# A change to a kernel

A Trainium2 kernel in raw Bass. Each change is traced through the code before it is run; then its result is given, and at the end why.

## The inputs

From the reference program:

~~~python
kernel_name = 'mk_gnn_preln_d2_gnn_r32_62fa8a'
~~~

The reference program's inputs, by name, type and shape:

~~~text
x: float32 [1250, 128]
src: int32 [20000]
dst: int32 [20000]
edge_attr_4: float32 [20000, 4]
L0_gnn_W: float32 [128, 128]
L0_gnn_b_W: float32 [128]
L0_gnn_a_src: float32 [128]
L0_gnn_a_dst: float32 [128]
L0_gnn_a_b: float32 [1]
L0_gnn_res_W: float32 [128, 128]
L0_gnn_res_b: float32 [128]
L0_gnn_Wi: float32 [384, 128]
L0_gnn_Wh_g: float32 [384, 128]
L0_gnn_bi: float32 [384]
L0_gnn_bh: float32 [384]
L1_gnn_W_edge: float32 [4, 128, 128]
L1_gnn_b_edge: float32 [4, 128]
L1_gnn_W_ih: float32 [384, 128]
L1_gnn_W_hh: float32 [384, 128]
L1_gnn_b_ih: float32 [384]
L1_gnn_b_hh: float32 [384]
~~~

## The kernel

This version passes the check below. Parts that the changes do not touch are left out, as marked.

~~~python
from contextlib import ExitStack
from collections import namedtuple
import numpy as np
import concourse.bass as bass
from concourse import mybir
ALU = mybir.AluOpType
ACT = mybir.ActivationFunctionType
AX = mybir.AxisListType
F32 = mybir.dt.float32
F16 = mybir.dt.float16
BF16 = mybir.dt.bfloat16
F8 = mybir.dt.float8e4
I32 = mybir.dt.int32
U16 = mybir.dt.uint16
P = 128
N = 1250
E = 20000
TYPES = 4
STEPS = 4
NT = -(-N // P)
NP = NT * P
LAST = N - (NT - 1) * P
ET = -(-E // P)
EFULL = E // P
EREST = E - EFULL * P
GROUP = 6
LANE_PARTS = 3
SIXTH = 10923
WIN = 64
NW = NP // WIN
ETP = -(-ET // GROUP) * GROUP
assert all((n * SIXTH) >> 16 == n // GROUP for n in range(2 * P))
SLOTS = NW * ETP
CELLS = NT * WIN
HALF = CELLS // 2
CH = 256
NCH = NP // CH
BASE = 16
SPLIT = 4096.0
UNIT = 512.0
LOW_NIBBLES = 0x0F0F
EARLY = 6
# ... lines 43 to 48 stand in the diff
def build(nc, x, src, dst, attr, W, b_W, a_src, a_dst, a_b, res_W, res_b, Wi, Wh_g, bi, bh,
          W_edge, b_edge, W_ih, W_hh, b_ih, b_hh, out):
    with ExitStack() as ctx:
        def sb(name, shape, dt):
            return ctx.enter_context(nc.sbuf_tensor(name, shape, dt))
# ... lines 54 to 57 left out
        def sems(tag, names):
            return namedtuple("Semaphores", names)(*(sem(tag + n) for n in names.split()))
        ident = sb("ident", [P, P], F32)
        diff = sb("diff", [P, P], F32)
        ones = sb("ones", [P, P], F32)
        iota = sb("iota", [P, CELLS], F16)
# ... lines 64 to 68 left out
        pick = sb("pick", [P, TYPES, TYPES], F16)
# ... lines 70 to 75 stand in the diff
        def carve(shape, dt, size):
            lo, n = used[0], size * int(np.prod(shape))
# ... lines 78 to 98 left out
        aS = carve([2, CH], F32, 4)
# ... lines 100 to 115 left out
        table = sb("table", [1, 3, NW], I32)
        fields = sb("fields", [P, 3, ETP], F32)
# ... lines 118 to 129 stand in the diff
            "p (a i n b) -> p a i n b", a=2, i=NT, b=2)
# ... lines 131 to 158 stand in the diff
        var_e = sb("var_e", [P, NT], F32)
# ... lines 160 to 167 stand in the diff
            "p (u l) -> p u l", u=GROUP)
        total = sb("total", [P, 2], F32)
        verdict = sb("verdict", [1, 2], F32)
        general = sb("general", [1, 1], I32)
        wn = sb("wn", [P, NWT, P], F32)
        wT = sb("wT", [P, NWT, P], F32)
        brow = sb("brow", [NB, P], F32)
        bcol = sb("bcol", [P, NB], F32)
# ... lines 176 to 178 left out
        big = ps("big", [P, 4, 512])
        small = ps("small", [P, 4, 512])
        psA, psB, psC, psD = (small[:, q] for q in range(4))
# ... lines 182 to 193 stand in the diff
        F = sems("f_", "ps out")
        V = sems("v_", "total total_ps verdict general")
        Z = sems("z_", "weights cells slot pair window counts sums kept biased zero nodes nodes_sb taken")
        block = ctx.enter_context(nc.Block())
        def fwin(f):
            return f.rearrange("p (i d) -> p i d", i=NT)
        def there(n):
            return not isinstance(n, int) or 0 <= n < NT
        def later(n, k=1):
            return not isinstance(n, int) or n >= k
# ... lines 204 to 207 left out
        def slow_tile(s, J, t):
            return NT + (s * NT + J) * TYPES + t
# ... lines 210 to 216 stand in the diff
            sp.wait_ge(C.pads, 4)
# ... lines 218 to 239 left out
        def _(pool):
# ... lines 241 to 250 left out
            g.iota(row_down[:], pattern=[[-P, 2]], base=2 * P, channel_multiplier=-1, **kw).then_inc(C.iota, 1)
            g.iota(iota[:], pattern=[[1, CELLS]], base=0, channel_multiplier=0, **kw).then_inc(C.iota, 1)
            g.memset(one_row[:], 1.0).then_inc(C.const, 1)
# ... lines 254 to 261 stand in the diff
                g.memset(pick[:, t, t:t + 1], UNIT).then_inc(C.const, 1)
            def window_cells(j, half):
                if later(j, 2):
# ... lines 265 to 307 stand in the diff
                    last = g.tensor_tensor(cell_w[:, half], fields[:, 2],
                                           base_w[:, bass.ds(2 * J + half, 1)].to_broadcast([P, ETP]), ALU.subtract)
                last.then_inc(Z.cells, 1)
            pool.wait_ge(V.general, 1)
            flag = pool.value_load(general[0:1, 0:1], min_val=0, max_val=1)
# ... lines 313 to 320 stand in the diff
                    with pool.Fori(0, NT) as J:
                        with pool.Fori(0, TYPES) as t:
                            slow_cells(slow_tile(s, J, t), J)
        @block.scalar
        def _(act):
# ... lines 326 to 343 left out
            def layernorm_relu(r, tiles=range(NT)):
                act.wait_ge(S0.norm, r + 1)
                for i in tiles:
                    last = a.activation(hn[:, i], xn[:, i], ACT.Relu, bias=nmr[:, i:i + 1],
                                        scale=rstd[:, i:i + 1])
                last.then_inc(S0.hn, 1)
            def evac(J, half):
                act.wait_ge(K.window, 2 * J + half + 1)
                if J > 0:
                    act.wait_ge(K.digits, J)
                o = packed[:].rearrange("p (i d) -> p i d", i=NT)[:, :, half * WIN:(half + 1) * WIN]
# ... lines 355 to 413 stand in the diff
                       ).then_inc(S0.w_sb, 1)
            act.wait_ge(S0.w_T, 1)
            a.copy(wT[:, 0:2], psD[:, 0:2 * P].rearrange("p (m o) -> p m o", o=P)).then_inc(S0.w_sb, 1)
            a.copy(bcol[:], psD[:, 2 * P:2 * P + NB]).then_inc(S0.bias_sb, 1)
            layernorm_relu(0)
            act.wait_ge(S0.h_T, 1)
            a.copy(hT[:], smallf[:, 0:NP]).then_inc(S0.h_sb, 1)
# ... lines 421 to 459 stand in the diff
                if not first:
# ... lines 461 to 463 left out
                a.activation(hnb[:, q], bank_n[:, CH:2 * CH], ACT.Identity, bias=gb[:, layer, 3:4],
                             scale=0.5).then_inc(G.rz, 1)
            def cell_new(g, q, first=False):
                act.wait_ge(G.vv, g + 1)
# ... lines 468 to 475 stand in the diff
                    cell_new(c, c % 2, c < 2)
            def slow_counts(n):
                act.wait_ge(Z.window, 2 * n + 3)
                o = count32.rearrange("p (i d) -> p i d", i=NT)
                for half in range(2):
                    last = a.copy(o[:, :, half * WIN:(half + 1) * WIN].rearrange("p (b i) d -> p b i d", b=2),
                                  big[:, 2 * half:2 * half + 2, 0:HALF].rearrange("p b (i d) -> p b i d", d=WIN))
                last.then_inc(Z.counts, 1)
# ... lines 484 to 503 stand in the diff
                a.activation(h16[0][:, tiles, 0], hn[:, tiles], ACT.Copy, scale=SPLIT).then_inc(T.init, 1)
            act.wait_ge(X.hT_ps, 1)
# ... lines 506 to 552 left out
        def _(dve):
            v = nc.vector
            n = [0]
            def link(ins):
                n[0] += 1
                ins.then_inc(S0.chain, 1)
# ... lines 559 to 564 stand in the diff
            link(v.tensor_scalar(tmp_i[:, 1], dst_r, WIN - 1, None, ALU.bitwise_and))
# ... lines 566 to 591 left out
            v.scalar_tensor_tensor(fields_r[:, 1], notb[:, 2], float(BASE ** 3 - BASE ** 2), fields_r[:, 1],
                                   ALU.mult, ALU.add).then_inc(S0.rows, 1)
# ... lines 594 to 600 stand in the diff
            link(v.tensor_tensor(rg_f[:, 1], up, rg_f[:, 0], ALU.subtract))
            link(v.tensor_scalar(rg_i[:, 0], rg_f[:, 1], GROUP - 1.0, float(SIXTH), ALU.add, ALU.mult))
# ... lines 603 to 648 left out
            def read_digits(n):
                dve.wait_ge(K.evac, 2 * n + 2)
                pk = packed[:].rearrange("p (i d) -> p i d", i=NT)
                v.tensor_scalar(nibbles[:, 0, :, n * P:(n + 1) * P], pk, LOW_NIBBLES, None, ALU.bitwise_and)
# ... lines 653 to 681 stand in the diff
                v.scalar_tensor_tensor(lmax_col[:], logit_col[:], SLOPE, logit_col[:], ALU.mult,
# ... lines 683 to 733 stand in the diff
                    dve.wait_ge(G.vv, g)
                v.scalar_tensor_tensor(uu, rz[:, q, 0], 1.0, hnb[:, q], ALU.add, ALU.mult).then_inc(G.uu, 1)
# ... lines 736 to 740 left out
            def cell_back(c, g, q):
# ... lines 742 to 745 left out
                v.scalar_tensor_tensor(ee, rz[:, q, 1], 1.0, dd, ALU.add, ALU.mult).then_inc(G.ee, 1)
                dve.wait_ge(G.ee, g + 1)
# ... lines 748 to 773 stand in the diff
                    if c > 1:
                        layer_sum(c - 2)
                cell_back(NCH - 1, NCH - 1, (NCH - 1) % 2)
                layer_sum(NCH - 2)
                layer_sum(NCH - 1)
            def slow_hots(n, kind):
                dve.wait_ge(Z.cells, n + 1)
                dve.sem_inc(Z.taken, 1)
                for half in range(2):
                    with dve.Fori(0, ETP // GROUP) as k:
                        for u in range(GROUP):
# ... lines 785 to 788 left out
                            v.tensor_scalar(lane_slot[:, u], iota[:, 0:P],
                                            fields[:, 0, bass.ds(GROUP * k + u, 1)], None,
                                            ALU.is_equal).then_inc(Z.pair, 1)
            dve.wait_ge(V.general, 1)
# ... lines 793 to 801 stand in the diff
                v.memset(by_type[:, TYPES * ETP:], 1.0).then_inc(Z.weights, 1)
# ... lines 803 to 821 stand in the diff
            last.then_inc(S0.stats, 1)
# ... lines 823 to 886 left out
        def _(pe):
# ... lines 888 to 903 left out
            def spans():
                for lo in range(0, NP, 512):
                    yield lo, min(NP, lo + 512)
# ... lines 907 to 920 left out
            for lo, hi in spans():
                last = mm(smallf[:, lo:hi], wT[:, W_GAT], hT[:, lo:hi], start=True, stop=True)
            last.then_inc(S0.WhT_ps, 1)
# ... lines 924 to 932 stand in the diff
            def window(j, half, tiles_of):
                if later(j, 2):
                    pe.wait_ge(K.evac, j - 1)
                for b in range(2):
                    mm(big[:, 2 * half + b, 0:HALF], zero16[:, 0:P], zero16[:], start=True, stop=False,
                       skip_group_check=True)
                first, tiles, ahead = tiles_of
                with pe.Fori(0, tiles, GROUP) as k:
# ... lines 941 to 943 left out
                    for u in range(0, GROUP, 2):
# ... lines 945 to 951 left out
                        last.then_inc(K.slot, 2)
                for b in range(2):
# ... lines 954 to 1003 stand in the diff
                for m in range(4):
# ... lines 1005 to 1032 stand in the diff
                bank_rz, bank_n = cell_banks(layer, q)
                r, z, nx, nh = bank_rz[:, 0:CH], bank_rz[:, CH:2 * CH], bank_n[:, 0:CH], bank_n[:, CH:2 * CH]
# ... lines 1035 to 1044 left out
                mm(z, wT[:, wx + 1], aS[:, q], start=False, stop=True, **kw).then_inc(G.gates, 1)
# ... lines 1046 to 1075 stand in the diff
                        nodes_turn(c - 2)
                nodes_turn(NCH - 2)
                nodes_turn(NCH - 1)
            def slow_window(n):
                for half in range(2):
                    pe.wait_ge(Z.counts, n + 1)
                    for b in range(2):
                        mm(big[:, 2 * half + b, 0:HALF], zero16[:, 0:P], zero16[:], start=True, stop=False,
                           skip_group_check=True)
                    with pe.Fori(0, ETP // GROUP) as k:
                        for u in range(GROUP):
# ... lines 1087 to 1091 left out
                            last.then_inc(Z.slot, 1)
                    for b in range(2):
# ... lines 1094 to 1099 stand in the diff
                aggregate(NT - 1)
                pe.wait_ge(S0.w_sb, 5)
                pe.sem_inc(Z.slot, GROUP)
                pe.sem_inc(Z.window, 1)
                pe.sem_inc(Z.counts, 1)
# ... lines 1105 to 1121 stand in the diff
            pe.wait_ge(G.vv, NCH)
# ... lines 1123 to 1260 left out
~~~

## The check

Each version is built for the chip and then run in the instruction-level simulator with its race detector on. The run must end, and the outputs must be finite and agree with the reference within bounds. A version can fail by a data race, a semaphore race, a deadlock, NaN or inf, wrong values, a read of memory that it has not written, or a refusal by the build. The simulator fills memory that was never written with NaN and refuses most reads of bytes that still belong to an earlier tile. The race detector takes semaphore waits and drains, with what follows from them, as order. Queue order serves between TensorE's matmuls and transposes, except in the row-tile case below; on another engine it does not order a compute instruction's write after an earlier compute instruction's read, whatever the distance. It also counts as data races, when nothing orders them, two engines on one PSUM bank and 32-partition quadrant, reads included; two matmuls from different row tiles of one tiling mode into one bank and quadrant; and two Pool instructions in which different Q7 cores both read or both write the same 16 partitions, the cores being counted from each operand's start partition. A wait on an engine's compute instruction covers its earlier compute instructions. Most reads of SBUF or PSUM bytes last written under another tensor's name are refused, padding included.

## Change 1, to the kernel above

~~~diff
--- before.py
+++ after.py
@@ -43,6 +43,7 @@
 SLOPE = 0.2
 EPS = 1e-5
 FAR = 1e30
+LOWEST = -1e20
 PAD_DST = 1 << 13
 W_GAT, W_RES, W_GI, W_GH, W_EDGE, W_IH, W_HH, NWT = 0, 1, 2, 5, 8, 12, 15, 18
 B_W, A_SRC, A_DST, B_RES, B_GI, B_GH, B_IH, B_HH, B_EDGE, NB = 0, 1, 2, 3, 4, 7, 10, 13, 16, 20
@@ -70,6 +71,8 @@
         eps = sb("eps", [P, NT], F32)
         power = sb("power", [P, NT], F32)
         few = sb("few", [P, 1], F32)
+        ident16 = sb("ident16", [P, P], F16)
+        a_rows = sb("a_rows", [P, P], F32)
         far = sb("far", [P, 1], F32)
         store = sb("store", [P, ETP * P], BF16)
         used = [0]
@@ -118,12 +121,11 @@
         cell_w = sb("cell_w", [P, 2, ETP], F32)
         cell_hot = sb("cell_hot", [P, GROUP, CELLS], BF16)
         packed = sb("packed", [P, NT * P], U16)
-        wide = sb("wide", [P, 2 * NT * P], F32)
+        wide = sb("wide", [P, NT * P + (TYPES + 1) * ETP], F32)
         pair_sum = sb("pair_sum", [P, NT * P], U16)
-        halves = wide[:, 0:NT * P].bitcast(U16).rearrange("p (u n) -> p u n", u=2)
-        count = sb("count", [P, 3, NT * P], F16)
+        count = sb("count", [P, NT * P], F32)
         count_sum = sb("count_sum", [P, NT], F32)
-        excess = wide[:, NT * P:NT * P + NT * P // 2].bitcast(BF16)
+        excess = sb("excess", [P, NT * P], BF16)
         excess_sum = sb("excess_sum", [P, NT], F32)
         nibbles = sb("nibbles", [P, 2, NT, NP], U16)
         A8 = nibbles[:].rearrange("p a i n -> p (a i n)").bitcast(F8).rearrange(
@@ -131,28 +133,24 @@
         deg = sb("deg", [TYPES, NP], F32)
         absent = sb("absent", [P, NT * P], F32)
         masked = absent
-        top = sb("top", [P, P], F32)
+        s_rows = sb("s_rows", [P, NT * P], F32)
         top_col = sb("top_col", [P, 1], F32)
         logit_col = sb("logit_col", [P, 1], F32)
         lmax_col = sb("lmax_col", [P, 1], F32)
         shift_col = sb("shift_col", [P, 2], F32)
-        diag = sb("diag", [P, 2, P], F32)
         exp_a = sb("exp_a", [P, NT * P], F32)
         exp_b = sb("exp_b", [P, NT * P], F32)
-        denom = sb("denom", [P, P], F32)
-        denom_r = sb("denom_r", [P, P], F32)
-        s_src = sb("s_src", [P, NT], F32)
-        s_neg = sb("s_neg", [P, NT], F32)
-        s_neg2 = sb("s_neg2", [P, NT], F32)
+        denom = sb("denom", [P, 1], F32)
+        denom_r = sb("denom_r", [P, 1], F32)
         s_dst = sb("s_dst", [P, NT], F32)
         ab_col = sb("ab_col", [P, 1], F32)
         xn = sb("xn", [P, NT, P], F32)
         hn = sb("hn", [P, NT, P], F32)
         hT = sb("hT", [P, NP], F32)
         WhT = sb("WhT", [P, NP], F32)
-        Wh = sb("Wh", [P, NT, P], F32)
-        attnT = sb("attnT", [P, NP], F32)
-        prob = WhT
+        Wh = sb("Wh", [P, NT, P + 1], F32)
+        attn = sb("attn", [P, NT, P], F32)
+        probT = WhT
         biasT = WhT
         stats = sb("stats", [P, NT, 6], F32)
         mv = sb("mv", [P, NT, 2], F32)
@@ -160,8 +158,8 @@
         rstd = sb("rstd", [P, NT], F32)
         nmr = sb("nmr", [P, NT], F32)
         count32 = wide[:, 0:NT * P]
-        assert 2 * NT * P >= NT * P + (TYPES + 1) * ETP
         by_type = wide[:, NT * P:NT * P + (TYPES + 1) * ETP]
+        pair_f8 = pair_sum[:].bitcast(F8).rearrange("p (i d b) -> p i d b", i=NT, b=2)
         spare = nibbles[:].rearrange("p a i n -> p (a i n)")
         sums = spare[:, 0:2 * TYPES * NP].bitcast(F32).rearrange("p (t n) -> p t n", t=TYPES)
         lane_slot = spare[:, 2 * TYPES * NP:2 * TYPES * NP + GROUP * P].bitcast(BF16).rearrange(
@@ -182,12 +180,12 @@
         smallf = small[:].rearrange("p b c -> p (b c)")
         bigf = big[:].rearrange("p b c -> p (b c)")
         L = sems("ld_", "attr src dst x w0 w1 w2 w3 w4 w5 w6 bias ab bedge out")
-        C = sems("c_", "iota pads const ident pool0 free")
+        C = sems("c_", "iota pads const ident ident16 pool0 free")
         S0 = sems("s0_", "chain rows ranks ranks_T best best_T table fields_T fields "
                   "w_T w_sb bias_sb hn stats var rstd norm lanes "
-                  "h_T h_sb WhT_ps WhT Wh_T Wh s_ps s_cols bias2_ps bias2")
-        K = sems("k_", "cellw taken pair slot window evac digits psum_ count excess absent masked top topT colmax "
-                 "logit lmax shift diag shiftrow gaps gap exps probs agg denom recip attn conv deg degsb counted")
+                  "h_T h_sb WhT_ps WhT Wh_T Wh a_rows s_ps s_rows s_dst bias2_ps bias2")
+        K = sems("k_", "cellw taken pair slot window evac digits conv countT absent counted excess rowmax logit "
+                 "lmax shift exps larger probs probT probsb agg denom recip attn deg degsb")
         G = sems("g_", "B_ps B_sb a_ps aS gates rz uu vv n dd ee h turn")
         T = sems("t_", "ps hi lo init init_lo")
         X = sems("x_", "ps sum stats hT_ps hT")
@@ -210,7 +208,13 @@
         def slow_edges(n, half, k, u):
             return (n * 2 + half) * ETP + k * GROUP + u
         def cell_banks(layer, q):
-            return (big[:, 2], big[:, 3]) if layer == 0 and q == 0 else (psC, psD)
+            if layer == 1:
+                return psC, psD
+            return ((big[:, 2], big[:, 3]), (psB, psC))[q]
+        def nodes_bank(c):
+            return psA[:, c % 2 * CH:(c % 2 + 1) * CH]
+        def degree_bank(n):
+            return big[0:TYPES, 2 + n // 4 % 2]
         @block.sync
         def _(sp):
             rest = EFULL - P
@@ -254,8 +258,9 @@
             g.memset(zero16[:], 0.0).then_inc(C.const, 1)
             g.memset(eps[:], EPS).then_inc(C.const, 1)
             g.memset(power[:], -0.5).then_inc(C.const, 1)
-            g.memset(few[:], 1.0 - TYPES * (BASE - 1)).then_inc(C.const, 1)
+            g.memset(few[:], 1.0 - BASE).then_inc(C.const, 1)
             g.memset(ones[:], 1.0).then_inc(C.const, 1)
+            g.memset(Wh[:, :, P:P + 1], 1.0).then_inc(C.const, 1)
             g.memset(pick[:], 0.0).then_inc(C.pool0, 1)
             pool.wait_ge(C.pool0, 1)
             for t in range(TYPES):
@@ -265,43 +270,15 @@
                     pool.wait_ge(K.window, j - 1)
                 g.tensor_tensor(cell_w[:, half], fields[:, 2],
                                 base_w[:, bass.ds(j, 1)].to_broadcast([P, ETP]), ALU.subtract).then_inc(K.cellw, 1)
-            def probabilities(n, counts):
-                pool.wait_ge(K.exps, n + 1)
-                if later(n):
-                    pool.wait_ge(K.agg, n)
-                g.tensor_tensor(prob[:], exp_a[:], counts, ALU.mult).then_inc(K.probs, 1)
-            def mask_scores(n):
-                pool.wait_ge(K.absent, n + 1)
-                g.tensor_tensor(fwin(masked[:]), s_src[:].unsqueeze(2).to_broadcast([P, NT, P]),
-                                fwin(absent[:]), ALU.subtract).then_inc(K.masked, 1)
             def norm_scale(r):
                 pool.wait_ge(S0.stats, r + 1)
                 g.tensor_tensor(var_e[:], mv[:, :, 1], eps[:], ALU.add).then_inc(S0.var, 1)
                 pool.wait_ge(S0.var, r + 1)
                 g.tensor_tensor(rstd[:], var_e[:], power[:], ALU.pow).then_inc(S0.rstd, 1)
-            def turn(J, r):
-                if there(J):
-                    window_cells(2 * J + 1, 1)
-                if there(J - 2):
-                    mask_scores(J - 2)
-                if there(J + 1):
-                    window_cells(2 * J + 2, 0)
-                if there(J - 3):
-                    probabilities(J - 3, count[:, r])
             norm_scale(0)
             pool.wait_ge(S0.fields, 2)
-            window_cells(0, 0)
-            for J in range(2):
-                turn(J, J)
-            pool.wait_ge(S0.s_cols, 3)
-            for J in range(2, 4):
-                turn(J, J % 3)
-            loops = (NT - 5) // 3
-            with pool.Fori(0, loops) as k:
-                for u in range(3):
-                    turn(3 * k + 4 + u, (1 + u) % 3)
-            for J in range(4 + 3 * loops, NT + 3):
-                turn(J, J % 3)
+            for j in range(NW):
+                window_cells(j, j % 2)
             def slow_cells(n, J):
                 pool.wait_ge(Z.window, 2 * n + 1)
                 for half in range(2):
@@ -313,8 +290,6 @@
             with pool.If(flag):
                 with pool.Fori(0, NT) as J:
                     slow_cells(J, J)
-                    mask_scores(NT + J)
-                    probabilities(NT + J, count32)
             norm_scale(1)
             with pool.If(flag):
                 with pool.Fori(0, STEPS) as s:
@@ -355,59 +330,54 @@
                 a.copy(o.rearrange("p (b i) d -> p b i d", b=2),
                        big[:, 2 * half:2 * half + 2, 0:HALF].rearrange("p b (i d) -> p b i d", d=WIN)
                        ).then_inc(K.evac, 1)
-            def count_all(n):
+            def absences(n):
+                act.wait_ge(K.countT, n + 1)
+                if later(n):
+                    act.wait_ge(K.exps, n)
+                a.activation(absent[:], smallf[:, 0:NP], ACT.Relu, bias=far[:, 0:1], scale=-FAR).then_inc(K.absent, 1)
+            def counts_out(n, total=None):
+                if later(n):
+                    act.wait_ge(K.probs, n)
+                a.activation(count[:], smallf[:, 0:NP], ACT.Copy, accum_out=total).then_inc(K.counted, 1)
+            def excesses(n):
+                act.wait_ge(K.counted, n + 1)
                 if n > 0:
                     act.wait_ge(K.excess, n)
-                a.activation(excess, count[:, n % 3], ACT.Copy,
-                             accum_out=count_sum[:, n:n + 1]).then_inc(K.counted, 1)
-            def absences(n, counts):
-                if later(n):
-                    act.wait_ge(K.top, n)
-                a.activation(absent[:], counts, ACT.Relu, bias=far[:, 0:1], scale=-FAR).then_inc(K.absent, 1)
-            def excesses(n):
-                act.wait_ge(K.counted, n + 1)
-                a.activation(excess, count[:, n % 3], ACT.Relu, bias=few[:, 0:1],
+                a.activation(excess[:], count[:], ACT.Relu, bias=few[:, 0:1],
                              accum_out=excess_sum[:, n:n + 1]).then_inc(K.excess, 1)
-            def diagonals(n):
+            def exponentials(n):
                 act.wait_ge(K.shift, n + 1)
                 if later(n):
-                    act.wait_ge(K.shiftrow, n)
-                a.activation(diag[:, 0], ident[:], ACT.Copy, scale=shift_col[:, 0:1])
-                a.activation(diag[:, 1], ident[:], ACT.Copy, scale=shift_col[:, 1:2]).then_inc(K.diag, 1)
-            def gaps(n):
-                act.wait_ge(K.shiftrow, n + 1)
+                    act.wait_ge(K.probT, n)
+                a.activation(exp_a[:], masked[:], ACT.Exp, bias=shift_col[:, 0:1])
+                a.activation(exp_b[:], masked[:], ACT.Exp, bias=shift_col[:, 1:2], scale=SLOPE).then_inc(K.exps, 1)
+            def probs_out(n):
+                act.wait_ge(K.probT, n + 1)
                 if later(n):
-                    act.wait_ge(K.probs, n)
-                    act.wait_ge(K.gap, n)
-                for i in range(NT):
-                    a.activation(exp_a[:, i * P:(i + 1) * P], psA[:, 0:P], ACT.Relu,
-                                 bias=s_neg[:, i:i + 1], scale=-1.0)
-                    last = a.activation(exp_b[:, i * P:(i + 1) * P], psA[:, P:2 * P], ACT.Relu,
-                                        bias=s_neg2[:, i:i + 1], scale=-1.0)
-                last.then_inc(K.gaps, 1)
-            def exponential(n):
-                act.wait_ge(K.gap, n + 1)
-                a.activation(exp_a[:], exp_a[:], ACT.Exp, scale=-1.0).then_inc(K.exps, 1)
-            def degrees(n):
-                act.wait_ge(K.deg, n + 1)
-                a.copy(deg[:, bass.ts(n, P)], psD[0:TYPES, 0:P]).then_inc(K.degsb, 1)
+                    act.wait_ge(K.agg, n)
+                a.copy(probT[:], smallf[:, 0:NP]).then_inc(K.probsb, 1)
+            def attn_out(n, J):
+                act.wait_ge(K.recip, n + 1)
+                a.activation(attn[:, bass.ds(J, 1)].rearrange("p a d -> p (a d)"), psD[:, 0:P], ACT.Copy,
+                             scale=denom_r[:, 0:1]).then_inc(K.attn, 1)
+            def degrees(lo, hi):
+                act.wait_ge(K.deg, hi)
+                a.copy(deg[:, lo * P:hi * P], degree_bank(lo)[:, 0:(hi - lo) * P]).then_inc(K.degsb, 1)
             def turn(J):
                 if there(J - 1):
                     evac(J - 1, 1)
+                if there(J - 3):
+                    probs_out(J - 3)
+                if there(J - 4):
+                    attn_out(J - 4, J - 4)
                 if there(J - 2):
-                    degrees(J - 2)
-                    act.wait_ge(K.count, J - 1)
-                    absences(J - 2, count[:, (J - 2) % 3])
-                if there(J - 3):
-                    gaps(J - 3)
+                    exponentials(J - 2)
                 if there(J):
                     evac(J, 0)
-                if there(J - 3):
-                    exponential(J - 3)
-                if there(J - 2):
-                    count_all(J - 2)
-                    excesses(J - 2)
-                    diagonals(J - 2)
+                if there(J - 1):
+                    absences(J - 1)
+                    counts_out(J - 1, count_sum[:, J - 1:J])
+                    excesses(J - 1)
             def weights(k):
                 act.wait_ge(S0.w_T, 2 + k)
                 a.copy(wT[:, 2 + 4 * k:6 + 4 * k], big[:, k % 2].rearrange("p (m o) -> p m o", o=P)
@@ -421,39 +391,25 @@
             act.wait_ge(S0.WhT_ps, 1)
             act.wait_ge(S0.bias_sb, 1)
             a.activation(WhT[:], smallf[:, 0:NP], ACT.Identity, bias=bcol[:, B_W:B_W + 1]).then_inc(S0.WhT, 1)
+            act.wait_ge(C.const, 7 + TYPES)
+            a.activation(a_rows[:], ones[:], ACT.Copy, scale=bcol[:, A_SRC:A_SRC + 1]).then_inc(S0.a_rows, 1)
             act.wait_ge(S0.s_ps, 1)
             act.wait_ge(L.ab, 16)
-            sc = psD[:, 0:2 * NT].rearrange("p (i c) -> p i c", c=2)
-            a.activation(s_src[:], sc[:, :, 0], ACT.Copy).then_inc(S0.s_cols, 1)
-            a.activation(s_neg[:], sc[:, :, 0], ACT.Copy, scale=-1.0)
-            a.activation(s_neg2[:], sc[:, :, 0], ACT.Copy, scale=-SLOPE).then_inc(S0.s_cols, 1)
-            a.activation(s_dst[:], sc[:, :, 1], ACT.Identity, bias=ab_col[:, 0:1]).then_inc(S0.s_cols, 1)
+            a.copy(s_rows[:], smallf[:, 0:NP]).then_inc(S0.s_rows, 1)
+            a.activation(s_dst[:], psD[:, 0:NT], ACT.Identity, bias=ab_col[:, 0:1]).then_inc(S0.s_dst, 1)
             act.wait_ge(S0.Wh_T, 1)
-            a.copy(Wh[:], smallf[:, 0:NP].rearrange("p (i o) -> p i o", o=P)).then_inc(S0.Wh, 1)
-            for J in range(NT):
+            a.copy(Wh[:, :, 0:P], smallf[:, 0:NP].rearrange("p (i o) -> p i o", o=P)).then_inc(S0.Wh, 1)
+            for J in range(NT + 1):
                 turn(J)
-            evac(NT - 1, 1)
-            act.wait_ge(K.count, NT - 1)
-            absences(NT - 2, count[:, (NT - 2) % 3])
-            gaps(NT - 3)
-            exponential(NT - 3)
-            diagonals(NT - 2)
-            degrees(NT - 2)
-            act.wait_ge(K.count, NT)
-            absences(NT - 1, count[:, (NT - 1) % 3])
-            count_all(NT - 2)
-            excesses(NT - 2)
-            gaps(NT - 2)
             weights(0)
             weights(1)
-            exponential(NT - 2)
-            diagonals(NT - 1)
-            count_all(NT - 1)
-            excesses(NT - 1)
+            degrees(0, 4)
+            turn(NT + 1)
             weights(2)
             weights(3)
-            gaps(NT - 1)
-            degrees(NT - 1)
+            degrees(4, 8)
+            turn(NT + 2)
+            degrees(8, 10)
             def cell_gates(layer, g, q, first=False):
                 bank_rz, bank_n = cell_banks(layer, q)
                 act.wait_ge(G.gates, g + 1)
@@ -468,8 +424,9 @@
                 if not first:
                     act.wait_ge(G.h, g - 1)
                 a.activation(nn[:, q], vv[:, q], ACT.Tanh).then_inc(G.n, 1)
-            def first_cells():
+            def first_cells(after_first):
                 cell_gates(0, 0, 0, True)
+                after_first()
                 for c in range(NCH):
                     if c + 1 < NCH:
                         cell_gates(0, c + 1, (c + 1) % 2, c == 0)
@@ -484,20 +441,18 @@
             act.wait_ge(V.general, 1)
             flag = act.value_load(general[0:1, 0:1], min_val=0, max_val=1)
             with act.If(flag):
-                exponential(NT - 1)
+                attn_out(NT - 1, NT - 1)
                 act.wait_ge(Z.weights, 1)
                 with act.Fori(0, NT) as J:
-                    act.wait_ge(K.probs, NT + J)
                     slow_counts(J)
-                    act.wait_ge(Z.counts, J + 2)
-                    absences(NT + J, count32)
-                    diagonals(NT + J)
-                    gaps(NT + J)
-                    exponential(NT + J)
-                first_cells()
+                    absences(NT + J)
+                    counts_out(NT + J)
+                    exponentials(NT + J)
+                    probs_out(NT + J)
+                    attn_out(NT + J, J)
+                first_cells(lambda: None)
             with act.If(1 - flag):
-                exponential(NT - 1)
-                first_cells()
+                first_cells(lambda: attn_out(NT - 1, NT - 1))
             for k, tiles in enumerate((slice(0, EARLY), slice(EARLY, NT))):
                 layernorm_relu(1, range(tiles.start, tiles.stop))
                 act.wait_ge(S0.hn, 2 + k)
@@ -559,6 +514,7 @@
                 dve.wait_ge(S0.chain, n[0])
             dve.wait_ge(C.iota, 6)
             v.tensor_scalar(ident[:], diff[:], 0.0, None, ALU.is_equal).then_inc(C.ident, 1)
+            v.tensor_scalar(ident16[:], diff[:], 0.0, UNIT, ALU.is_equal, ALU.mult).then_inc(C.ident16, 1)
             v.memset(far[:], FAR).then_inc(C.free, 1)
             dve.wait_ge(L.dst, 48)
             v.tensor_scalar(tmp_i[:, 0], dst_r, 6, None, ALU.logical_shift_right)
@@ -594,7 +550,7 @@
             dve.wait_ge(S0.ranks_T, 1)
             v.tensor_reduce(best40[:], psA[0:2 * NW, 0:2 * P], AX.X, ALU.max).then_inc(S0.best, 1)
             dve.wait_ge(S0.best_T, 1)
-            dve.wait_ge(C.const, 6 + TYPES)
+            dve.wait_ge(C.const, 7 + TYPES)
             up, down = psB[0:1, 0:NW], psB[0:1, NW:2 * NW]
             link(v.tensor_scalar(rg_f[:, 1], down, -1.0, 2.0 * P, ALU.mult, ALU.add))
             link(v.tensor_tensor(rg_f[:, 0], rg_f[:, 1], up, ALU.min))
@@ -653,29 +609,17 @@
                 v.tensor_scalar(nibbles[:, 1, :, n * P:(n + 1) * P], pk, 4, LOW_NIBBLES,
                                 ALU.logical_shift_right, ALU.bitwise_and).then_inc(K.digits, 1)
                 dve.wait_ge(K.digits, n + 1)
+                if later(n):
+                    dve.wait_ge(K.countT, n)
                 v.tensor_tensor(pair_sum[:].rearrange("p (i d) -> p i d", i=NT), nibbles[:, 0, :, n * P:(n + 1) * P],
                                 nibbles[:, 1, :, n * P:(n + 1) * P], ALU.add).then_inc(K.conv, 1)
-                dve.wait_ge(K.conv, n + 1)
-                v.tensor_scalar(halves[:, 0], pair_sum[:], 255, None, ALU.bitwise_and)
-                v.tensor_scalar(halves[:, 1], pair_sum[:], 8, None, ALU.logical_shift_right).then_inc(K.psum_, 1)
-                dve.wait_ge(K.psum_, n + 1)
-                if later(n, 3):
-                    dve.wait_ge(K.probs, n - 2)
-                    dve.wait_ge(K.excess, n - 2)
-                v.tensor_tensor(count[:, n % 3], halves[:, 0], halves[:, 1], ALU.add).then_inc(K.count, 1)
-            def gap(n):
-                dve.wait_ge(K.gaps, n + 1)
-                v.tensor_tensor(exp_a[:], exp_a[:], exp_b[:], ALU.min).then_inc(K.gap, 1)
-            def source_max(n):
-                dve.wait_ge(K.masked, n + 1)
-                if later(n):
-                    dve.wait_ge(K.topT, n)
-                v.tensor_reduce(top[:], masked[:].rearrange("p (i d) -> p d i", i=NT), AX.X,
-                                ALU.max).then_inc(K.top, 1)
-            def shifts(n, J):
-                dve.wait_ge(K.topT, n + 1)
-                v.tensor_reduce(top_col[:], psC[:, 0:P], AX.X, ALU.max).then_inc(K.colmax, 1)
-                dve.wait_ge(K.colmax, n + 1)
+            def row_max(n, J):
+                dve.wait_ge(K.absent, n + 1)
+                if not isinstance(n, int):
+                    dve.sem_inc(Z.taken, 1)
+                v.tensor_tensor_reduce(masked[:], s_rows[:], absent[:], 1.0, LOWEST, ALU.subtract, ALU.max,
+                                       top_col[:, 0:1]).then_inc(K.rowmax, 1)
+                dve.wait_ge(K.rowmax, n + 1)
                 sd = s_dst[:, bass.ds(J, 1)]
                 v.tensor_tensor(logit_col[:], top_col[:], sd, ALU.add).then_inc(K.logit, 1)
                 dve.wait_ge(K.logit, n + 1)
@@ -683,51 +627,52 @@
                                        ALU.max).then_inc(K.lmax, 1)
                 dve.wait_ge(K.lmax, n + 1)
                 if later(n):
-                    dve.wait_ge(K.diag, n)
+                    dve.wait_ge(K.exps, n)
                 v.tensor_tensor(shift_col[:, 0:1], sd, lmax_col[:], ALU.subtract)
                 v.scalar_tensor_tensor(shift_col[:, 1:2], sd, SLOPE, lmax_col[:], ALU.mult,
                                        ALU.subtract).then_inc(K.shift, 1)
-            def normalise(n, J):
+            def weigh(n):
+                dve.wait_ge(K.exps, n + 1)
+                v.tensor_tensor(exp_a[:], exp_a[:], exp_b[:], ALU.max).then_inc(K.larger, 1)
+                dve.wait_ge(K.larger, n + 1)
+                dve.wait_ge(K.counted, n + 1)
+                v.tensor_tensor(exp_a[:], exp_a[:], count[:], ALU.mult).then_inc(K.probs, 1)
+            def reciprocals(n):
                 dve.wait_ge(K.agg, n + 1)
-                v.tensor_scalar(denom[:], psB[:, P:2 * P], 1e-30, None, ALU.max).then_inc(K.denom, 1)
+                v.tensor_scalar(denom[:], psD[:, P:P + 1], 1e-30, None, ALU.max).then_inc(K.denom, 1)
                 dve.wait_ge(K.denom, n + 1)
+                if later(n):
+                    dve.wait_ge(K.attn, n)
                 v.reciprocal(denom_r[:], denom[:]).then_inc(K.recip, 1)
-                dve.wait_ge(K.recip, n + 1)
-                v.tensor_tensor(attnT[:, bass.ts(J, P)], psB[:, 0:P], denom_r[:], ALU.mult).then_inc(K.attn, 1)
             def turn(J):
                 if there(J):
                     one_hots(2 * J, 0, ranges[2 * J])
                 if there(J - 1):
                     read_digits(J - 1)
-                if J >= NT and there(J - 2):
-                    source_max(J - 2)
-                if there(J - 3):
-                    gap(J - 3)
-                if J < NT and there(J - 2):
-                    source_max(J - 2)
                 for j in (2 * J + 1, 2 * J + 2):
                     if j < NW:
                         ranges[j] = edge_tiles(dve, j)
-                if J >= NT and there(J - 2):
-                    shifts(J - 2, J - 2)
+                if there(J - 2):
+                    weigh(J - 2)
                 if there(J):
                     one_hots(2 * J + 1, 1, ranges[2 * J + 1])
-                if there(J - 4):
-                    normalise(J - 4, J - 4)
-                if J < NT and there(J - 2):
-                    shifts(J - 2, J - 2)
+                if there(J - 1):
+                    row_max(J - 1, J - 1)
+                if there(J - 3):
+                    reciprocals(J - 3)
             ranges = {0: edge_tiles(dve, 0)}
-            for J in range(NT + 2):
+            for J in range(NT + 1):
                 turn(J)
             dve.wait_ge(K.counted, NT)
             dve.wait_ge(K.excess, NT)
             v.tensor_reduce(total[:, 0:1], count_sum[:], AX.X, ALU.add)
             v.tensor_reduce(total[:, 1:2], excess_sum[:], AX.X, ALU.add).then_inc(V.total, 1)
             dve.wait_ge(V.total_ps, 1)
-            v.tensor_scalar(verdict[:, 0:1], psC[0:1, 2 * P:2 * P + 1], float(E), None, ALU.not_equal)
-            v.tensor_scalar(verdict[:, 1:2], psC[0:1, 2 * P + 1:2 * P + 2], 0.0, None, ALU.is_gt).then_inc(V.verdict, 1)
+            v.tensor_scalar(verdict[:, 0:1], psD[0:1, 2 * P:2 * P + 1], float(E), None, ALU.not_equal)
+            v.tensor_scalar(verdict[:, 1:2], psD[0:1, 2 * P + 1:2 * P + 2], 0.0, None, ALU.is_gt).then_inc(V.verdict, 1)
             dve.wait_ge(V.verdict, 1)
             v.tensor_tensor(general[:], verdict[:, 0:1], verdict[:, 1:2], ALU.max).then_inc(V.general, 1)
+            turn(NT + 1)
             def cell_front(layer, g, q, first=False):
                 dve.wait_ge(G.rz, g + 1)
                 if later(g):
@@ -748,26 +693,24 @@
                 v.scalar_tensor_tensor(hT[:, cs], ee, 0.5, nn[:, q], ALU.mult, ALU.add).then_inc(G.h, 1)
             def attention_in(c):
                 dve.wait_ge(G.a_ps, c + 1)
-                dve.wait_ge(K.attn, CH // P * (c + 1))
                 if c >= 2:
                     dve.wait_ge(G.gates, c - 1)
-                v.scalar_tensor_tensor(aS[:, c % 2], big[:, c % 2, 0:CH], bcol[:, B_RES:B_RES + 1],
-                                       attnT[:, c * CH:(c + 1) * CH], ALU.add, ALU.add).then_inc(G.aS, 1)
+                v.tensor_scalar(aS[:, c % 2], big[:, c % 2, 0:CH], bcol[:, B_RES:B_RES + 1], None,
+                                ALU.add).then_inc(G.aS, 1)
             def layer_sum(c):
                 dve.wait_ge(X.ps, c + 1)
                 v.tensor_tensor(xn[:, 2 * c:2 * c + 2], xn[:, 2 * c:2 * c + 2],
-                                (psA, psB)[c % 2][:, 0:CH].rearrange("p (i d) -> p i d", d=P),
-                                ALU.add).then_inc(X.sum, 1)
+                                nodes_bank(c).rearrange("p (i d) -> p i d", d=P), ALU.add).then_inc(X.sum, 1)
                 dve.wait_ge(X.sum, c + 1)
                 for i in (2 * c, 2 * c + 1):
                     last = v.bn_stats(stats[:, i], xn[:, i])
                 last.then_inc(X.stats, 1)
-            def first_cells(before_last):
+            def first_cells(after_first):
                 for c in range(NCH):
                     cell_front(0, c, c % 2, c < 2)
+                    if c == 0:
+                        after_first()
                     if c + 2 < NCH:
-                        if c + 2 == NCH - 1:
-                            before_last()
                         attention_in(c + 2)
                     if c > 0:
                         cell_back(c - 1, c - 1, (c - 1) % 2)
@@ -793,9 +736,7 @@
             flag = dve.value_load(general[0:1, 0:1], min_val=0, max_val=1)
             with dve.If(flag):
                 turn(NT + 2)
-                turn(NT + 3)
                 dve.wait_ge(K.deg, NT)
-                dve.wait_ge(K.psum_, NT)
                 for t in range(TYPES):
                     v.tensor_scalar(by_type[:, t * ETP:(t + 1) * ETP], fields[:, 1], float(BASE ** t), None,
                                     ALU.is_equal)
@@ -803,19 +744,16 @@
                 dve.wait_ge(Z.weights, 1)
                 with dve.Fori(0, NT) as J:
                     slow_hots(J, TYPES)
-                    source_max(NT + J)
-                    shifts(NT + J, J)
-                    gap(NT + J)
-                    normalise(NT + J, J)
-                dve.wait_ge(K.attn, 2 * NT)
+                    row_max(NT + J, J)
+                    weigh(NT + J)
+                    reciprocals(NT + J)
                 attention_in(0)
                 attention_in(1)
                 first_cells(lambda: None)
             with dve.If(1 - flag):
                 attention_in(0)
                 attention_in(1)
-                turn(NT + 2)
-                first_cells(lambda: turn(NT + 3))
+                first_cells(lambda: turn(NT + 2))
             dve.wait_ge(X.stats, NCH)
             for i in range(NT):
                 last = v.bn_aggr(mv[:, i], stats[:, i])
@@ -924,9 +862,13 @@
             pe.wait_ge(S0.WhT, 1)
             pe.wait_ge(S0.bias_sb, 1)
             for i in range(NT):
-                last = mm(psD[:, 2 * i:2 * i + 2], WhT[:, i * P:(i + 1) * P], bcol[:, A_SRC:A_DST + 1],
-                          start=True, stop=True)
+                mm(psD[:, i:i + 1], WhT[:, i * P:(i + 1) * P], bcol[:, A_DST:A_DST + 1], start=True, stop=True,
+                   skip_group_check=True)
+            pe.wait_ge(S0.a_rows, 1)
+            for lo, hi in spans():
+                last = mm(smallf[:, lo:hi], a_rows[:], WhT[:, lo:hi], start=True, stop=True)
             last.then_inc(S0.s_ps, 1)
+            pe.wait_ge(S0.s_rows, 1)
             for i in range(NT):
                 last = t_.transpose(smallf[:, i * P:(i + 1) * P], WhT[:, i * P:(i + 1) * P], ident[:])
             last.then_inc(S0.Wh_T, 1)
@@ -954,50 +896,50 @@
                     last = mm(big[:, 2 * half + b, 0:HALF], zero16[:, 0:P], zero16[:], start=False, stop=True,
                               skip_group_check=True)
                 last.then_inc(K.window, 1)
+            def count_turn(n):
+                pe.wait_ge(K.conv, n + 1)
+                if n >= 2:
+                    pe.wait_ge(K.probsb, n - 1)
+                for i in range(NT):
+                    for b in range(2):
+                        last = mm(smallf[:, i * P:(i + 1) * P], pair_f8[:, i, :, b], ident16[:], start=(b == 0),
+                                  stop=(b == 1), skip_group_check=True)
+                last.then_inc(K.countT, 1)
+            def prob_turn(n, counted):
+                pe.wait_ge(K.probs, n + 1)
+                pe.wait_ge(K.absent, counted)
+                pe.wait_ge(K.counted, counted)
+                for i in range(NT):
+                    last = t_.transpose(smallf[:, i * P:(i + 1) * P], exp_a[:, i * P:(i + 1) * P], ident[:])
+                last.then_inc(K.probT, 1)
             def aggregate(n):
-                pe.wait_ge(K.probs, n + 1)
+                pe.wait_ge(K.probsb, n + 1)
                 if later(n):
                     pe.wait_ge(K.attn, n)
                 for i in range(NT):
-                    mm(psB[:, 0:P], Wh[:, i], prob[:, i * P:(i + 1) * P], start=(i == 0), stop=(i == NT - 1),
-                       skip_group_check=True)
-                for i in range(NT):
-                    last = mm(psB[:, P:2 * P], ones[:], prob[:, i * P:(i + 1) * P], start=(i == 0),
+                    last = mm(psD[:, 0:P + 1], probT[:, i * P:(i + 1) * P], Wh[:, i], start=(i == 0),
                               stop=(i == NT - 1), skip_group_check=True)
                 last.then_inc(K.agg, 1)
-            def top_turn(n):
-                pe.wait_ge(K.top, n + 1)
-                if later(n):
-                    pe.wait_ge(K.colmax, n)
-                t_.transpose(psC[:, 0:P], top[:], ident[:]).then_inc(K.topT, 1)
-            def shift_rows(n):
-                pe.wait_ge(K.diag, n + 1)
-                if later(n):
-                    pe.wait_ge(K.gaps, n)
-                mm(psA[:, 0:2 * P], ones[:], diag[:].rearrange("p c n -> p (c n)"), start=True, stop=True,
-                   skip_group_check=True).then_inc(K.shiftrow, 1)
-            def degrees(n):
-                pe.wait_ge(K.conv, n + 1)
-                if n > 0:
-                    pe.wait_ge(K.degsb, n)
-                for k in range(TYPES * NT):
-                    t, i = k // NT, k % NT
-                    last = mm(psD[0:TYPES, 0:P], pick[:, t], A8[:, t % 2, i, bass.ts(n, P), t // 2],
-                              start=(k == 0), stop=(k == TYPES * NT - 1), skip_group_check=True)
-                last.then_inc(K.deg, 1)
+            def degrees(lo, hi):
+                pe.wait_ge(K.degsb, lo // 8)
+                for n in range(lo, hi):
+                    for k in range(TYPES * NT):
+                        t, i = k // NT, k % NT
+                        last = mm(degree_bank(n)[:, n % 4 * P:(n % 4 + 1) * P], pick[:, t],
+                                  A8[:, t % 2, i, n * P:(n + 1) * P, t // 2],
+                                  start=(k == 0), stop=(k == TYPES * NT - 1), skip_group_check=True)
+                    last.then_inc(K.deg, 1)
             def turn(J):
-                if there(J - 2):
-                    degrees(J - 2)
-                if there(J - 3):
-                    shift_rows(J - 3)
                 if there(J):
                     window(2 * J, 0, edge_tiles(pe, 2 * J))
-                if there(J - 4):
-                    aggregate(J - 4)
+                if there(J - 1):
+                    count_turn(J - 1)
+                if there(J - 3):
+                    aggregate(J - 3)
                 if there(J):
                     window(2 * J + 1, 1, edge_tiles(pe, 2 * J + 1))
                 if there(J - 2):
-                    top_turn(J - 2)
+                    prob_turn(J - 2, min(J, NT))
             def weights(k):
                 if k >= 2:
                     pe.wait_ge(S0.w_sb, k)
@@ -1005,28 +947,31 @@
                     last = t_.transpose(big[:, k % 2, m * P:(m + 1) * P], wn[:, 2 + 4 * k + m], ident[:])
                 last.then_inc(S0.w_T, 1)
             pe.wait_ge(S0.lanes, LANE_PARTS)
-            pe.wait_ge(C.const, 6 + TYPES)
+            pe.wait_ge(C.const, 7 + TYPES)
             pe.wait_ge(S0.Wh, 1)
-            pe.wait_ge(S0.s_cols, 3)
+            pe.wait_ge(S0.s_dst, 1)
+            pe.wait_ge(C.ident16, 1)
             pe.sem_inc(K.slot, GROUP)
-            for J in range(NT + 1):
+            for J in range(NT):
                 turn(J)
             pe.wait_ge(K.evac, NW)
             for s in (L.w2, L.w3, L.w4, L.w5, L.w6):
                 pe.wait_ge(s, 16)
             weights(0)
             weights(1)
-            shift_rows(NT - 2)
+            count_turn(NT - 1)
             aggregate(NT - 3)
-            top_turn(NT - 1)
-            shift_rows(NT - 1)
+            degrees(0, 4)
+            prob_turn(NT - 2, NT)
             weights(2)
             weights(3)
+            degrees(4, 8)
             aggregate(NT - 2)
             pe.wait_ge(V.total, 1)
-            mm(psC[:, 2 * P:2 * P + 2], ones[:], total[:], start=True, stop=True,
+            mm(psD[:, 2 * P:2 * P + 2], ones[:], total[:], start=True, stop=True,
                skip_group_check=True).then_inc(V.total_ps, 1)
-            degrees(NT - 1)
+            prob_turn(NT - 1, NT)
+            degrees(8, 10)
             def gates(layer, c, g, q, back=0):
                 wx, wh = ((W_GI, W_GH), (W_IH, W_HH))[layer]
                 h = hT[:, c * CH:(c + 1) * CH]
@@ -1046,30 +991,30 @@
             def residual(c):
                 if c >= 2:
                     pe.wait_ge(G.aS, c - 1)
-                mm(big[:, c % 2, 0:CH], wT[:, W_RES], hT[:, c * CH:(c + 1) * CH], start=True,
-                   stop=True).then_inc(G.a_ps, 1)
+                pe.wait_ge(K.attn, CH // P * (c + 1))
+                mm(big[:, c % 2, 0:CH], wT[:, W_RES], hT[:, c * CH:(c + 1) * CH], start=True, stop=False,
+                   skip_group_check=True)
+                for i in range(2):
+                    last = mm(big[:, c % 2, i * P:(i + 1) * P], attn[:, 2 * c + i], ident[:], start=False, stop=(i == 1),
+                              skip_group_check=True)
+                last.then_inc(G.a_ps, 1)
             def nodes_turn(c):
                 pe.wait_ge(G.h, c + 1)
-                if c == 0:
-                    pe.wait_ge(K.gaps, NT)
-                if c == 1:
-                    pe.wait_ge(K.attn, NT)
                 if c >= 2:
                     pe.wait_ge(X.sum, c - 1)
                 for i in range(2):
-                    last = t_.transpose((psA, psB)[c % 2][:, i * P:(i + 1) * P],
+                    last = t_.transpose(nodes_bank(c)[:, i * P:(i + 1) * P],
                                         hT[:, c * CH + i * P:c * CH + (i + 1) * P], ident[:])
                 last.then_inc(X.ps, 1)
-            def first_cells(after_second):
+            def first_cells(after_first):
                 residual(0)
                 residual(1)
+                pe.wait_ge(K.degsb, 3)
+                pe.wait_ge(K.probsb, NT)
                 for c in range(NCH):
-                    if c == 1:
-                        pe.wait_ge(K.colmax, NT)
-                        pe.wait_ge(K.degsb, NT)
                     gates(0, c, c, c % 2, back=2 * (c >= 2))
-                    if c == 1:
-                        after_second()
+                    if c == 0:
+                        after_first()
                     if c + 2 < NCH:
                         residual(c + 2)
                     if c >= 2:
@@ -1094,6 +1039,12 @@
                         last = mm(big[:, 2 * half + b, 0:HALF], zero16[:, 0:P], zero16[:], start=False,
                                   stop=True, skip_group_check=True)
                     last.then_inc(Z.window, 1)
+            def slow_count_turn(n, J):
+                pe.wait_ge(Z.counts, J + 2)
+                pe.wait_ge(K.probsb, n)
+                for i in range(NT):
+                    last = t_.transpose(smallf[:, i * P:(i + 1) * P], count32[:, i * P:(i + 1) * P], ident[:])
+                last.then_inc(K.countT, 1)
             pe.wait_ge(V.general, 1)
             flag = pe.value_load(general[0:1, 0:1], min_val=0, max_val=1)
             with pe.If(flag):
@@ -1105,17 +1056,14 @@
                 pe.sem_inc(Z.biased, 1)
                 with pe.Fori(0, NT) as J:
                     slow_window(J)
-                    top_turn(NT + J)
-                    shift_rows(NT + J)
+                    slow_count_turn(NT + J, J)
+                    prob_turn(NT + J, NT + J + 1)
                     aggregate(NT + J)
-                pe.wait_ge(K.gaps, 2 * NT)
-                pe.wait_ge(K.colmax, 2 * NT)
                 pe.wait_ge(K.attn, 2 * NT)
                 first_cells(lambda: None)
             with pe.If(1 - flag):
                 pe.wait_ge(S0.w_sb, 5)
                 first_cells(lambda: aggregate(NT - 1))
-            pe.wait_ge(K.gaps, NT)
             pe.wait_ge(L.bedge, 16)
             pe.wait_ge(G.aS, NCH)
             pe.wait_ge(G.rz, NCH)
~~~

### Trace

1. Hunks in order:
 - Constants and buffers: `LOWEST`, `ident16`, `a_rows`, `s_rows`, `attn`; `wide`, `count`, `excess` and `denom` resized; `Wh` gains a 129th column; `top`, `diag`, `s_src` go.
 - Semaphores: `countT`, `rowmax`, `larger`, `probT`, `probsb` come in; the gap and top families go.
 - `cell_banks`: layer 0 now uses `big[2],big[3]` for q=0 and `psB,psC` for q=1. New `nodes_bank(c)` gives halves of `psA`; new `degree_bank`.
 - Pool: masking and probabilities leave. `few` becomes 1-BASE. A memset fills the ones column of `Wh`.
 - ACT: absences and counts come from PSUM `smallf`; exponentials, `probs_out`, `attn_out`; degrees in batches.
 - DVE: `pair_sum` only, `row_max`, `weigh`, `reciprocals`; the verdict reads `psD`; `layer_sum` reads `nodes_bank(c)`.
 - PE: `count_turn`, `prob_turn`, a new `aggregate`, batched degrees, residual plus attn transpose, and `nodes_turn` writing `nodes_bank`.

2. Is the transposed count right? `pair_f8[:, i, :, b]` is stationary, [source, dest], against `ident16` = 512·I, so the output is [dest, source] in `smallf[:, i*P:...]`. Bytes 0..15 are linear in 2^-9, so 512 restores integers. The b=1 matmul follows b=0 at once, so the next tile's `start=True`, which clears bits over the bank, comes after the group is complete. A byte of 16 or more decodes to at least 16, so `few` = -15 raises the excess and the general path recomputes. Values hold.

3. `smallf[:, 0:1280]` covers banks 0, 1 and half of 2. It is shared by counts and probabilities. `count_turn(n)` waits `K.probsb >= n-1`, so `probs_out(n-2)` is done. `prob_turn(n)` waits `K.absent` and `K.counted` at min(n+2, NT), so ACT has read count n+1 before the overwrite. For n=0: count 0, count 1, `prob_turn(0)` with counted 2, then `count_turn(2)` with probsb 1. At the tail, `prob_turn(9)` follows `aggregate(8)`, which waited probsb 9. No overlap here.

4. In-place `absent`/`masked`: `absences(n)` waits `K.exps >= n`, `row_max(n)` waits `K.absent >= n+1`, and `exponentials(n)` waits `K.shift`, which is later than `rowmax`. `count` is overwritten after `K.probs >= n`. ACT's read of `count` in `excesses(n-1)` precedes `counts_out(n)`; `excesses` increments `K.excess`. The printed `counts_out` waits only `K.probs`, not `K.excess`. Does anything order that write after the same-engine read? `excesses(n-1)` is ACT work before `exponentials(n-1)`, whose `K.exps` DVE `weigh(n-1)` waits before `K.probs`. A wait on an engine's compute instruction covers its earlier compute instructions, so that chain closes it.

5. `psD`: `aggregate(n)` waits `K.attn >= n`, and `attn_out` waits `K.recip`, so DVE and ACT reads of the bank are in sequence. The verdict matmul into columns 256..257 follows `aggregate(8)`. DVE `reciprocals(8)` sits in `turn(NT + 1)`, placed after `dve.wait_ge(V.total_ps, 1)`, and `attn_out(8)` waits for it. Ordered.

6. Deadlock at the tail: PE `weights(2)` needs ACT `weights(0)`, after ACT `turn(10)`. That turn needs countT 10, given by `count_turn(9)` already issued, and `K.probs` 9 from DVE `turn(10)`, whose `weigh(8)` needs exps 9, issued earlier in ACT `turn(10)`. PE `aggregate(8)` needs `probs_out(8)` in ACT `turn(11)`, which needs `prob_turn(8)`, already issued. `attn_out(9)` is after `cell_gates(0,0)`, `reciprocals(9)` after `cell_front(0,0)`, and `aggregate(9)` after `gates(0,0)`; `residual(4)` comes later at c=2. No cycle in the printed lines.

7. Degrees: banks 2, 3, 2. `degrees(8, 10)` waits `K.degsb >= 1`; layer 0 starts after `K.degsb >= 3` and `K.probsb >= NT`. Closed.

8. The node sums. Before, `nodes_turn(c)` wrote `(psA, psB)[c % 2]`, alternating banks. Now `nodes_bank(c)` is `psA[:, c % 2 * CH:...]`, 256 fp32 columns each: both halves lie in one 2 KiB bank, on all four quadrants. Can PE write one half while VectorE reads the other? The Trainium skill's PSUM page says a collision goes by bank and quadrant, disjoint columns included.

9. Run the end, NCH=5. After its loop PE issues `nodes_turn(3)` then `nodes_turn(4)`. `nodes_turn(4)` waits `G.h >= 5` and `X.sum >= 3`, that is `layer_sum(2)` done. DVE ends with `cell_back(4)`, which gives `G.h` 5, then `layer_sum(3)`, then `layer_sum(4)`. `layer_sum(3)` waits `X.ps >= 4`, met by `nodes_turn(3)`, then reads `psA[:, 256:512]`. `nodes_turn(4)` writes `psA[:, 0:256]`. The increment that would order them is `X.sum` 4, and PE waits only for 3; `G.h` 5 is signalled before `layer_sum(3)`. In the other direction `layer_sum(3)` needs `X.ps` 4, not 5. Neither side waits for the other.

10. A middle trip: DVE iteration c=2 does `cell_back(1)` (`G.h` 2), then `layer_sum(0)` on half 0. PE at c=3 does `gates(0, 3)`, then `nodes_turn(1)`, which waits `G.h >= 2` with no `X.sum` wait and writes half 1. Some waits inside `gates` are left out, but the tail pair of step 9 has no hidden lines between its two calls. Both paths, fast and general, run this `first_cells`.

11. Other operands: `Wh[:, :, P:P+1]` is memset under `C.const`, and PE waits 7+TYPES. `a_rows` is gated by `S0.a_rows`. `tensor_tensor_reduce` has two SBUF inputs starting at partition 0. Space moves by only about +1.4 KB per partition, and the total cannot be formed.

12. Weighing: the arithmetic and the attention pipeline appear sound, and no cycle or unwritten read was found. The forecast is a PSUM bank race on `psA` between PE `nodes_turn(c)` and VectorE `layer_sum(c-1)`, unordered for c=4 whatever the timing, since the wait that suited two banks (`X.sum >= c-1`) is one short for a single bank.

Verdict before the run: it fails with a data race (chance of passing: 5 in 100).

### Result

The version failed with a data race.

~~~text
PsumBankConflict: PSUM bank conflict (core 0): PE WRITE(small) and the earlier DVE READ(small) both use PSUM bank 4, partitions 0-31, and nothing orders them: the earlier instruction is DVE instruction #432 and engine PE is only synchronized with DVE instructions through #431.
Prior Instruction I-3952 : DVE TensorTensor wait:S[x_ps]>=1 out=[dt.float32@xn_set:[[1280, 128], [1, 256]]] in=[dt.float32@xn_set:[[1280, 128], [1, 256]], dt.float32@small_set:[[2048, 128], [1, 256]]] op=AluOpType.add  update:S[x_sum]++1
Current Instruction I-8365 :  PE Matmult wait:S[g_h]>=2 out=[dt.float32@small_set+256:[[2048, 128], [1, 128]]] in=[dt.float32@ident_set:[[128, 128], [1, 128]], dt.float32@hT_set+256:[[1280, 128], [1, 128]]] start_tensor_calc=True stop_tensor_calc=True is_transpose=True tile_size=(128, 128) tile_position=(0, 0) 
~~~

## Trying a fix

Steps 8 to 10 found this. I-8365 is `nodes_turn(1)` (`g_h` at 2, `small_set+256`); I-3952 is `layer_sum(0)`. A single bank needs `X.sum >= c`. A similar omission: general `slow_window(0)` reuses `big[2]` without waiting for ACT's last `K.degsb`.

~~~diff
--- before.py
+++ after.py
@@ -1001,6 +1001,6 @@
             def nodes_turn(c):
                 pe.wait_ge(G.h, c + 1)
-                if c >= 2:
-                    pe.wait_ge(X.sum, c - 1)
+                if c >= 1:
+                    pe.wait_ge(X.sum, c)
                 for i in range(2):
                     last = t_.transpose(nodes_bank(c)[:, i * P:(i + 1) * P],
@@ -1055,4 +1055,5 @@
                 pe.sem_inc(Z.counts, 1)
                 pe.sem_inc(Z.biased, 1)
+                pe.wait_ge(K.degsb, 3)
                 with pe.Fori(0, NT) as J:
                     slow_window(J)
~~~

Each node transpose now follows the previous `layer_sum`. That sum needs `X.ps` from the previous `nodes_turn` and earlier gates and residuals, all issued by PE before: for c=4, `layer_sum(3)` follows `cell_back(4)`, whose gates PE has already issued. So no cycle arises. The `K.degsb` wait is met by ACT before its branch. No buffer grows. The remaining risk is a later fault in left-out layer 1 lines that this stop hid. Chance of passing: 86 in 100.

The patched version passed the check.

The pass confirms that the `X.sum` order removes the reported race and that the run ends without a cycle; the patched version was not run on a chip. The `X.sum` hunk cures the fault and keeps the single bank: it rules out the overlap between one chunk's transposes and the previous chunk's sum, which that bank forbids anyway. No run tested the `K.degsb` hunk alone, and no result shows that the general branch ran.

## Why change 1 failed

The check's statement counts accesses by two engines to one PSUM bank and 32-partition quadrant as a race where nothing orders them, whatever the columns. Before the change, alternating `psA` and `psB` put neighbouring chunks in different banks, so `X.sum >= c - 1` sufficed. On a chip, the Trainium skill's PSUM page says, an overlapping TensorE write and VectorE read there raise `PSUM_COLLISION`, and colliding reads mostly return wrong data.

The trace in hindsight. The forecast was right. The message settles step 10's doubt about left-out lines in `gates`: nothing there orders the reported pair. Step 9's c=4 pair is also unordered by the printed waits, though the message names only the c=1 pair; the patched version orders it too.

Step 1 lists `excess` among the resized buffers, but it keeps its 1,280 BF16 elements per partition and only gets a buffer of its own.

Step 6 says without limit that "`attn_out(9)` is after `cell_gates(0,0)`". That holds only in the `1 - flag` branch; the general branch calls `attn_out(NT - 1, NT - 1)` before `first_cells`. The same limit applies to the step's `reciprocals(9)` and `aggregate(9)`, since the general branch also runs DVE's `turn(NT + 2)` and PE's `aggregate(NT - 1)` before `first_cells`.

Of the later users of the degree banks, step 7 tested only the last degree batch and layer 0 and left `slow_window` untested, so its "Closed" is too broad. In the general branch no printed wait of the failing version orders `slow_window`'s first writes to `big` bank 2 after ACT's last `degrees` read, and the patched version adds `pe.wait_ge(K.degsb, 3)` there. The message does not bear on that question.

To carry over. When a change packs two alternating PSUM buffers into one bank, recheck by bank and quadrant the order between any two engines that use it, reads included: a wait on the read two chunks back does not by itself order the write after the read of the chunk just before, which now uses the same bank.
